# A change to a kernel

A Trainium2 kernel in raw Bass. Each change is traced through the code before it is run; then its result is given, and at the end why.

## The inputs

From the reference program:

~~~python
kernel_name = 'mk_seq_preln_d2_jaxref_r8_0a0efd'
~~~

The reference program's inputs, by name, type and shape:

~~~text
L0_attn_x: float32 [8, 256, 128]
L0_attn_qkv_w: float32 [384, 128]
L0_attn_qkv_b: float32 [384]
L0_attn_out_w: float32 [128, 128]
L0_attn_out_b: float32 [128]
L0_attn_decay_alpha: float32 [16]
L0_ffn_weight: float32 [128, 128]
L0_ffn_aux_weight1: float32 [128, 128]
L0_ffn_aux_weight2: float32 [128, 128]
L0_ffn_bias: float32 [128]
L1_attn_W_q: float32 [128, 128]
L1_attn_W_k: float32 [128, 128]
L1_attn_W_v: float32 [128, 128]
L1_attn_W_o: float32 [128, 128]
L1_attn_W_down_kv: float32 [128, 32]
L1_attn_W_up_k: float32 [32, 128]
L1_attn_W_up_v: float32 [32, 128]
L1_ffn_k0: bool [256, 512]
L1_ffn_k1: bool [512, 512]
L1_ffn_k2: bool [512, 128]
L1_ffn_s0: float32 []
L1_ffn_s1: float32 []
L1_ffn_s2: float32 []
~~~

## The kernel

This version passes the check below. Parts that the changes do not touch are left out, as marked.

~~~python
from contextlib import ExitStack
import concourse.bass as bass
from concourse import mybir
F32 = mybir.dt.float32
F16 = mybir.dt.float16
I32 = mybir.dt.int32
U32 = mybir.dt.uint32
U8 = mybir.dt.uint8
ACT = mybir.ActivationFunctionType
ALU = mybir.AluOpType
P = 128
B, T, D = 8, 256, 128
H, HD = 16, 8
ITEMS = 2 * B
QT = T // P
HALF = H // 2
FEAT = 512
EPS = 1e-5
LAMBDA = 0.01
M_QK = M_V = M_ACC = M_ATT = M_PROJ = M_OUT = 1
M_XN = M_FT = M_F0 = 0
M_MAX = (1, 0)
M_HID = (0, 0, 0, 1)
ROW_MAX = 96
ROW_POS = 97
K_SCORE, K_DIAG, K_OFF = 96, 97, 101
RING = 8
NEG_BIG = -3.0e38
ONE_ONE = 0x3C003C00
SCALE = (HD ** -0.5, D ** -0.5)
ORDER = [HALF * r + 2 * j + e for r in range(2) for e in range(2) for j in range(4)]
def layer_of(item):
    return item // B
def pairs(items):
    return items + max(0, items - B)
def build(nc, a):
    with ExitStack() as ctx:
        program(nc, ctx, a)
def program(nc, ctx, a):
    def sb(name, shape, dt=F32):
        return ctx.enter_context(nc.sbuf_tensor(name, shape, dt))
    def sem(name):
        return ctx.enter_context(nc.semaphore(name))
    def need(eng, semaphore, value):
        if value > 0:
            eng.wait_ge(semaphore, value)
# ... lines 47 to 69 left out
    ones_row = sb("ones_row", [1, P])
    eps_c = sb("eps_c", [P, QT])
    mhalf = sb("mhalf", [P, QT])
    al = sb("al", [P, H + 1])
    al_tmp = sb("al_tmp", [P, 4, H + 1])
    toe_i = sb("toe_i", [P, 3 * P], I32)
    toe = sb("toe", [P, 3 * P])
# ... lines 77 to 93 left out
    stack = sb("stack", [P, 2, 4, H, T], F16)
    vpad = sb("vpad", [P, 2, QT, H, 32])
    probs = sb("probs", [P, RING, QT, T])
# ... lines 97 to 99 left out
    parts = sb("parts", [P, 2, 4, T], F16)
    stats = sb("stats", [P, QT, 6])
    mv = sb("mv", [P, QT, 2])
    vpe = sb("vpe", [P, QT])
    rstd = sb("rstd", [P, QT])
    xn = sb("xn", [P, QT, D])
    xn_t = sb("xn_t", [P, 2, T])
    mx = sb("mx", [P, 2 * H])
    negmax = sb("negmax", [2 * HALF, 2, P], F16)
# ... lines 109 to 111 left out
    att_t = sb("att_t", [P, T])
    fstats = sb("fstats", [P, QT, 6])
    fmv = sb("fmv", [P, QT, 2])
    fvpe = sb("fvpe", [P, QT])
    frstd = sb("frstd", [P, QT])
    fxn = sb("fxn", [P, QT, D])
    fxn_t = sb("fxn_t", [P, T])
# ... lines 119 to 124 left out
    bank = [ctx.enter_context(nc.psum_tensor(f"bank{i}", [P, 512], F32)) for i in range(8)]
    ps_score, ps_main, ps_alt, ps_acc, ps_m = bank[0:2], bank[2:4], bank[4], bank[5], bank[6:8]
    def dram(name, shape):
        return nc.dram_tensor(name, shape, F16, kind="Internal").ap()
# ... lines 129 to 144 left out
    iota_ready = sem("iota_ready")
    const_ready = sem("const_ready")
    stack_zero = sem("stack_zero")
    stack_clear = sem("stack_clear")
    vpad_zero = sem("vpad_zero")
    w0_ps = sem("w0_ps")
    w0_sb = sem("w0_sb")
# ... lines 152 to 164 left out
    pos_loaded = sem("pos_loaded")
# ... lines 166 to 170 left out
    ln_stats = sem("ln_stats")
    ln_rstd = sem("ln_rstd")
    ln_xn = sem("ln_xn")
    xnt_ps = sem("xnt_ps")
    xnt_sb = sem("xnt_sb")
# ... lines 176 to 189 left out
    maxt_sb = sem("maxt_sb")
# ... lines 191 to 195 left out
    pv_done = sem("pv_done")
# ... lines 197 to 201 left out
    attt_sb = sem("attt_sb")
    proj_ps = sem("proj_ps")
    x_biased = sem("x_biased")
    x_attended = sem("x_attended")
    f_stats = sem("f_stats")
    f_rstd = sem("f_rstd")
    f_xn = sem("f_xn")
    ft_ps = sem("ft_ps")
# ... lines 210 to 213 left out
    f_lo = sem("f_lo")
    h_ps = sem("h_ps")
    h_sb = sem("h_sb")
    h_lo = sem("h_lo")
# ... lines 218 to 220 left out
    def x_item(item):
        b = item % B
        return x_sb[:, b * QT:(b + 1) * QT, :]
    proj = ((w0_t[:, 0, :], w0_t[:, 1, :], w0_t[:, 2, :], w0_t[:, 3, :]),
            (w1_raw[:, 0, :], w_eff[:, 0, :], w_eff[:, 1, :], w1_raw[:, 3, :]))
    def max_loads(groups):
        return 16 * groups + 16 * max(0, groups - 2 * B)
    def pe_weights(pe, step):
        if step == 0:
            pe.wait_ge(wkv_ready, 1)
            pe.transpose(ps_alt[:, 0:D], wkv[:, :], ident[:, :])
            pe.transpose(ps_alt[:, D:2 * D], ffn0_raw[:, 0, :], ident[:, :])
            mm = pe.matmul(ps_alt[0:1, 2 * D:3 * D], bias0_cols[:, 2:3], w0_t[:, 3, :], start=True, stop=True)
        elif step == 1:
            pe.wait_ge(wp_sb, 1)
            pe.matmul(ps_acc[0:32, 0:D], down_raw[:, :], wt2[:, 0, :], start=True, stop=True)
            pe.matmul(ps_acc[:, D:2 * D], ffn0_raw[:, 1, :], wt2[:, 1, :], start=True, stop=True)
            pe.wait_ge(brow_ready, 1)
            mm = pe.matmul(ps_acc[:, 2 * D:3 * D], ones_row[:, :], bias_row[:, :], start=True, stop=True)
        else:
            pe.wait_ge(wp_sb, 2)
            pe.matmul(ps_alt[:, 0:D], down_t[:, :], up_raw[:, 0, :], start=True, stop=True)
            pe.matmul(ps_alt[:, D:2 * D], down_t[:, :], up_raw[:, 1, :], start=True, stop=True)
            mm = pe.matmul(ps_alt[:, 2 * D:3 * D], wa_t[:, :], ffn0_raw[:, 2, :], start=True, stop=True)
        mm.then_inc(wp_ps, 1)
# ... lines 246 to 256 left out
    m_last = [None, None]
    def m_free(pe, m):
        if m_last[m] is not None:
            pe.wait_ge(*m_last[m])
    def pe_scores(pe, it, s):
        h, par = ORDER[s], it % 2
# ... lines 263 to 269 left out
    def pe_logits(pe, it, s):
        h, par = ORDER[s], it % 2
        c = 16 * it + s
        if s % HALF == 0:
            pe.wait_ge(max_loaded, max_loads(2 * it + s // HALF + 1))
            if layer_of(it):
                pe.wait_ge(ld_u[par][s // HALF], 96 * ((it - B) // 2 + 1))
        need(pe, probs_ready, c - 1)
        main = ps_main[s % 2]
        def key(v, rows, t):
            return stack[0:rows, par, v, h, t * P:(t + 1) * P]
        def query(v, rows, lo, hi):
            return stack[0:rows, par, v, h, lo:hi]
        if layer_of(it) == 0:
            if c == 0:
                pe.wait_ge(pos_loaded, 64)
                pe.wait_ge(al_id_ready, 1)
            for t in range(QT):
                o = 1 - t
                d0, f0 = t * T + t * P, t * T + o * P
                pe.matmul(main[:, d0:d0 + P], key(1, K_DIAG, t), query(0, K_DIAG, t * P, t * P + P), start=True, stop=False)
                pe.matmul(main[:, d0:d0 + P], dist16[:, :], al_id[:, 0, h, :], start=False, stop=False)
                pe.matmul(main[:, d0:d0 + P], dist16[:, :], al_id[:, 1, h, :], start=False, stop=True)
                mm = pe.matmul(main[:, f0:f0 + P], key(1, K_OFF, t), query(0, K_OFF, o * P, o * P + P), start=True, stop=True)
        else:
            pe.matmul(main[:, 0:T], key(1, K_DIAG, 0), query(0, K_DIAG, 0, T), start=True, stop=True)
            pe.matmul(main[:, T:2 * T], key(3, K_DIAG, 1), query(2, K_DIAG, 0, T), start=True, stop=True)
            need(pe, chosen, c - 16 * B)
            pe.matmul(ps_alt[:, 0:P], key(3, K_DIAG, 0), query(2, K_DIAG, 0, P), start=True, stop=True)
            mm = pe.matmul(ps_alt[:, P:2 * P], key(1, K_DIAG, 1), query(0, K_DIAG, P, T), start=True, stop=True)
        mm.then_inc(logits_ps, 1)
    def pe_pv(pe, it, g):
        need(pe, probs_ready, 16 * it + 4 * g + 4)
        if g == 0:
            need(pe, acc_ready, it)
            pe.wait_ge(v_sb, it + 1)
        r, e = g // 2, g % 2
        for t in range(QT):
            for j in range(4):
                mm = pe.matmul(ps_acc[32 * j:32 * j + 32, r * T:(r + 1) * T],
                               vpad[:, it % 2, t, HALF * r + 2 * j + e, :], probs[:, (4 * g + j) % RING, t, :],
                               start=(e == 0 and t == 0), stop=(e == 1 and t == 1))
        mm.then_inc(pv_done, 1)
    def pe_max_t(pe, it, half):
        pe.wait_ge(max_ready, 16 * it + 8 * half + 8)
        m = M_MAX[half]
        m_free(pe, m)
        pe.transpose(ps_m[m][0:16, 0:P], mx[:, 16 * half:16 * half + 16], ident[:, :]).then_inc(maxt_ps, 1)
        m_last[m] = (maxt_sb, 2 * it + half + 1)
    def pe_transpose_pair(pe, m, src):
        for t in range(QT):
            mm = pe.transpose(ps_m[m][:, t * P:(t + 1) * P], src[:, t, :], ident[:, :])
        return mm
    def pe_hidden(pe, it, g):
        m = M_HID[g]
        n1 = it - B
        if g == 0:
            pe.wait_ge(f_lo, n1 + 1)
        if g == 2:
            pe.wait_ge(h_lo, 4 * n1 + 2)
        m_free(pe, m)
        for j in range(2):
            k0 = (2 * (g % 2) + j) * P
            terms = [(w_ff0[:, k0:k0 + P], fx16[:, p, :]) for p in range(2)] if g < 2 else \
                    [(w_ff1[:, k, k0:k0 + P], fh[:, 0, p, k, :]) for k in range(4) for p in range(2)]
            for n, (w, v) in enumerate(terms):
                mm = pe.matmul(ps_m[m][:, j * T:(j + 1) * T], w, v, start=(n == 0), stop=(n == len(terms) - 1))
        mm.then_inc(h_ps, 1)
        m_last[m] = (h_sb, 4 * n1 + g + 1)
    def pe_iteration(pe, i):
        for s in range(H):
            if has(i):
                pe_scores(pe, i, s)
            if has(i - 1):
                pe_logits(pe, i - 1, s)
            if s == 0 and has(i - 1):
                pe_max_t(pe, i - 1, 1)
            if s % 4 == 1 and s > 1 and has(i - 1):
                pe_pv(pe, i - 1, s // 4 - 1)
            if s == 1 and has(i - 2):
                pe_pv(pe, i - 2, 3)
            if s == 1 and has(i + 1):
                pe.wait_ge(xnt_sb, i + 2)
                m_free(pe, M_QK)
                for w in range(2):
# ... lines 355 to 367 left out
                m_free(pe, M_FT)
                pe_transpose_pair(pe, M_FT, fxn).then_inc(ft_ps, 1)
                m_last[M_FT] = (ft_sb, i - 2)
            if s == 5 and has(i - 2):
                pe.wait_ge(acc_ready, i - 1)
                m_free(pe, M_ACC)
                for blk in range(4):
# ... lines 375 to 383 left out
                    mm = pe.matmul(out, ones_row[:, :], bf_row[:, :], start=False, stop=True)
                mm.then_inc(f0_ps, 1)
                m_last[M_F0] = (f0_tanh, i - 2)
            if s in (8, 10) and has(i - 3) and layer_of(i - 3) == 1:
                pe_hidden(pe, i - 3, (s - 8) // 2)
            if s == 7 and has(i - 2):
                pe.wait_ge(att_ready, i - 1)
                m_free(pe, M_ATT)
                pe_transpose_pair(pe, M_ATT, att).then_inc(attt_ps, 1)
                m_last[M_ATT] = (attt_sb, i - 1)
            if s == 9 and has(i):
                pe_max_t(pe, i, 0)
            if s == 11 and has(i - 2):
                pe.wait_ge(attt_sb, i - 1)
                m_free(pe, M_PROJ)
                for t in range(QT):
                    mm = pe.matmul(ps_m[M_PROJ][:, t * D:(t + 1) * D], att_t[:, t * P:(t + 1) * P],
                                   proj[layer_of(i - 2)][3], start=True, stop=True)
                mm.then_inc(proj_ps, 1)
                m_last[M_PROJ] = (x_attended, i - 1)
            if s == 12 and has(i + 2):
                pe.wait_ge(ln_xn, i + 3)
                m_free(pe, M_XN)
                pe_transpose_pair(pe, M_XN, xn).then_inc(xnt_ps, 1)
                m_last[M_XN] = (xnt_sb, i + 3)
            if s == 13 and has(i - 4) and layer_of(i - 4) == 1:
                pe.wait_ge(h_lo, 4 * (i - 3 - B))
                m_free(pe, M_OUT)
                for t in range(QT):
                    for n, (k, p) in enumerate([(k, p) for k in range(4) for p in range(2)]):
                        mm = pe.matmul(ps_m[M_OUT][:, t * D:(t + 1) * D], fh[:, 1, p, k, t * P:(t + 1) * P],
                                       w_ff2[:, k, :], start=(n == 0), stop=(n == 7))
                mm.then_inc(h2_ps, 1)
                m_last[M_OUT] = (out_ready, i - 3 - B)
            if s in (14, 15) and has(i - 3) and layer_of(i - 3) == 1:
                pe_hidden(pe, i - 3, s - 12)
            if i == 0 and s in (4, 6, 8):
                pe_weights(pe, s // 2 - 2)
    def dve_stats(dve, it, x, st, semaphore):
        for t in range(QT):
            dve.bn_stats(st[:, t, :], x[:, t, :]).then_inc(semaphore, 1)
    def dve_mean(dve, it, st, m, semaphore):
        dve.wait_ge(semaphore, 4 * it + 2)
        for t in range(QT):
            dve.bn_aggr(m[:, t, :], st[:, t, :]).then_inc(semaphore, 1)
    def dve_iteration(dve, i):
        for s in range(H):
# ... lines 431 to 454 left out
                    dve_mean(dve, f, fstats, fmv, f_stats)
            if has(i + 1):
                n = i + 1
                if s == 4:
                    if layer_of(n) == 0:
                        dve.wait_ge(qk_out, n + 1)
                    else:
                        dve.wait_ge(xf_scaled, 2 * (n - B) + 1)
                    need(dve, bounced, 48 * pairs(n))
                    dve.tensor_copy(parts[:, 0, 0:2, :], xf[:, 0:2, :]).then_inc(hi_ready, 1)
                if s == 7 and layer_of(n) == 1:
                    dve.wait_ge(xf_scaled, 2 * (n - B) + 2)
                    dve.tensor_copy(parts[:, 0, 2:4, :], xf[:, 2:4, :]).then_inc(hi_ready, 1)
            if has(i - 2):
                m = i - 2
                if s == 5:
                    dve.wait_ge(acct_ps, m + 1)
                    den = ps_m[M_ACC][:, :].rearrange("p (b j c) -> p b j c", b=4, c=16)
                    dve.reciprocal(rden[:, :, :], den[:, :, :, HD]).then_inc(rden_ready, 1)
# ... lines 474 to 478 left out
                        tt = dve.tensor_tensor(att[:, t, :].rearrange("p (r j c) -> p r j c", r=2, c=HD), num, rd,
                                               ALU.mult)
                    tt.then_inc(att_ready, 1)
                if s == 12:
                    dve.wait_ge(proj_ps, m + 1)
                    if layer_of(m) == 0:
                        dve.wait_ge(x_biased, m + 1)
                    dve.tensor_tensor(x_item(m), ps_m[M_PROJ][:, 0:T].rearrange("p (t d) -> p t d", t=QT), x_item(m),
                                      ALU.add).then_inc(x_attended, 1)
            if s == 14 and has(i - 4) and layer_of(i - 4) == 1:
                b = i - 4 - B
                dve.wait_ge(h2_ps, b + 1)
                if b >= 2:
# ... lines 492 to 494 left out
                                         op0=ALU.mult, op1=ALU.add).then_inc(out_ready, 1)
            if has(i + 2):
                n = i + 2
                if s == 7:
                    if n == 0:
                        dve.wait_ge(ld_x0, 16)
                    elif n == 1:
                        dve.wait_ge(ld_x, 16)
                    elif layer_of(n) == 1:
                        dve.wait_ge(x_ffn0, n - B + 1)
                    dve_stats(dve, n, x_item(n), stats, ln_stats)
                if s == 8:
                    need(dve, ln_xn, n)
                    dve_mean(dve, n, stats, mv, ln_stats)
            if i == 0 and s == 5:
# ... lines 510 to 512 left out
    def max_store(eng, it, half):
        eng.wait_ge(maxt_sb, 2 * it + half + 1)
        need(eng, max_loaded, max_loads(2 * it + half + 1 - 4))
        eng.dma_start(dmax[it % 2][half].rearrange("h (t q) -> (h t) q", t=QT), negmax[:, half, :]).then_inc(max_stored, 16)
    def max_load(eng, it, half):
        eng.wait_ge(max_stored, 16 * (2 * it + half + 1))
        for v in range(1 + layer_of(it)):
            eng.dma_start(stack[ROW_MAX:ROW_MAX + 1, it % 2, 2 * v, HALF * half:HALF * (half + 1), :],
                          dmax[it % 2][half:half + 1]).then_inc(max_loaded, 16)
    def act_max(act, it, half):
        act.wait_ge(maxt_ps, 2 * it + half + 1)
        need(act, max_stored, 16 * (2 * it + half - 1))
        act.activation(negmax[:, half, :], ps_m[M_MAX[half]][0:16, 0:P], ACT.Copy, scale=-1.0).then_inc(maxt_sb, 1)
    def act_hidden(act, it, g):
        n = 4 * (it - B) + g
        act.wait_ge(h_ps, n + 1)
        if g == 0:
            act.wait_ge(s2_ready, 1)
        need(act, h_lo, n - 1)
        if g in (0, 1):
            need(act, h_ps, 4 * (it - B))
        else:
            need(act, h2_ps, it - B)
        l = g // 2
        act.activation(fh[:, l, 0, 2 * (g % 2):2 * (g % 2) + 2, :],
                       ps_m[M_HID[g]][:, :].rearrange("p (k c) -> p k c", k=2), ACT.Relu,
                       scale=s2_cols[:, l:l + 1])
        act.activation(fr[:, g % 2, :], ps_m[M_HID[g]][:, :], ACT.Relu,
                       scale=s2_cols[:, l:l + 1]).then_inc(h_sb, 1)
    def act_iteration(act, i):
        for s in range(H):
            if has(i - 1):
                c = 16 * (i - 1) + s
# ... lines 546 to 553 left out
            if s == 0 and has(i - 1):
                act_max(act, i - 1, 1)
                max_store(act, i - 1, 1)
            if s == 0 and has(i - 4) and layer_of(i - 4) == 1:
                act_hidden(act, i - 4, 3)
            if s == 2 and has(i + 1):
                n = i + 1
                act.wait_ge(qk_ps, n + 1)
                if layer_of(n) == 0:
# ... lines 563 to 571 left out
                                   ACT.Copy).then_inc(qk_out, 1)
            if s == 2 and has(i - 1):
                max_load(act, i - 1, 1)
            if s == 2 and has(i - 2):
                act.wait_ge(pv_done, 4 * (i - 1))
                need(act, acct_ps, i - 2)
                act.activation(acc_sb[:, :], ps_acc[:, :], ACT.Copy).then_inc(acc_ready, 1)
# ... lines 579 to 585 left out
                for e in range(2):
                    cp = act.activation(dst[:, :, e, e, 0:HD], src[:, :, e, :], ACT.Copy)
                cp.then_inc(v_sb, 1)
            if s == 6 and has(i - 3):
                f = i - 3
                act.wait_ge(ft_ps, f + 1)
                if layer_of(f) == 0:
# ... lines 593 to 597 left out
                    need(act, h_ps, 4 * (f - B) - 2)
                    act.activation(fx16[:, 0, :], ps_m[M_FT][:, 0:T], ACT.Copy)
                act.activation(fxn_t[:, :], ps_m[M_FT][:, 0:T], ACT.Copy).then_inc(ft_sb, 1)
            if s == 8 and has(i - 2):
                act.wait_ge(attt_ps, i - 1)
                need(act, proj_ps, i - 2)
                act.activation(att_t[:, :], ps_m[M_ATT][:, 0:T], ACT.Copy).then_inc(attt_sb, 1)
# ... lines 605 to 607 left out
                act.activation(fth[:, :], ps_m[M_F0][:, 0:T], ACT.Tanh).then_inc(f0_tanh, 1)
            if s in (9, 11) and has(i - 3) and layer_of(i - 3) == 1:
                act_hidden(act, i - 3, (s - 9) // 2)
            if s == 10 and has(i):
                act_max(act, i, 0)
                max_store(act, i, 0)
            if s == 12 and has(i):
                max_load(act, i, 0)
            if s == 13 and has(i + 2):
                act.wait_ge(xnt_ps, i + 3)
                need(act, v_ps, i + 1)
                act.activation(xn_t[:, i % 2, :], ps_m[M_XN][:, 0:T], ACT.Copy).then_inc(xnt_sb, 1)
# ... lines 620 to 629 left out
                    cp = act.activation(al_id[:, p, h, :], ident[:, :], ACT.Copy, scale=alf[:, p, h:h + 1])
                if s == H - 1:
                    cp.then_inc(al_id_ready, 1)
    def pool_norm(pool, it, m, v, r, out, st_sem, r_sem, xn_sem, out_sem):
        pool.wait_ge(st_sem, 4 * (it + 1))
        need(pool, xn_sem, it)
        pool.tensor_tensor(v[:, :], m[:, :, 1], eps_c[:, :], ALU.add).then_inc(r_sem, 1)
        pool.wait_ge(r_sem, 2 * it + 1)
        pool.tensor_tensor(r[:, :], v[:, :], mhalf[:, :], ALU.pow).then_inc(r_sem, 1)
        pool.wait_ge(r_sem, 2 * it + 2)
        need(pool, out_sem, it)
        for t in range(QT):
            ts = pool.tensor_scalar(out[:, t, :], x_item(it)[:, t, :], m[:, t, 0:1], r[:, t:t + 1],
                                    ALU.subtract, ALU.mult)
        ts.then_inc(xn_sem, 1)
    def pool_low(pool, k, v):
        pool.wait_ge(hi_ready, k + 1)
        pool.tensor_tensor(parts[:, 1, v:v + 2, :], xf[:, v:v + 2, :], parts[:, 0, v:v + 2, :],
                           ALU.subtract).then_inc(lo_ready, 1)
    def pool_scale(pool, n, form):
        if form == 0:
            pool.wait_ge(qk_out, n + 1)
            if n == B:
                pool.wait_ge(tab1_ready, 1)
                pool.wait_ge(lo_ready, B)
        pool.tensor_tensor(xf[:, 2 * form:2 * form + 2, :], qk_sb[:, :, :], rowscale[:, 2 * form:2 * form + 2, :],
                           ALU.mult).then_inc(xf_scaled, 1)
    def pool_hidden(pool, it, g):
        n = 4 * (it - B) + g
        pool.wait_ge(h_sb, n + 1)
        l, k = g // 2, 2 * (g % 2)
        pool.tensor_tensor(fh[:, l, 1, k:k + 2, :], fr[:, g % 2, :].rearrange("p (k c) -> p k c", k=2),
                           fh[:, l, 0, k:k + 2, :], ALU.subtract).then_inc(h_lo, 1)
    def pool_norm_attention(pool, it):
        pool_norm(pool, it, mv, vpe, rstd, xn, ln_stats, ln_rstd, ln_xn, xnt_ps)
    def pool_bias(pool, it):
        if it == 0:
            pool.wait_ge(wp_sb, 2)
        pool.wait_ge(ln_xn, it + 1)
        pool.tensor_tensor(x_item(it), x_item(it), bias_bc[:, :].unsqueeze(1).to_broadcast([P, QT, D]),
                           ALU.add).then_inc(x_biased, 1)
    def pool_iteration(pool, i):
        f, n = i - 3, i + 1
        if has(f):
            pool_norm(pool, f, fmv, fvpe, frstd, fxn, f_stats, f_rstd, f_xn, ft_ps)
        if has(n):
            if layer_of(n) == 0:
                pool_low(pool, n, 0)
            else:
                pool_scale(pool, n, 0)
                pool_scale(pool, n, 1)
                pool_low(pool, pairs(n), 0)
        if has(i - 4) and layer_of(i - 4) == 1:
            pool_hidden(pool, i - 4, 3)
        if has(f) and layer_of(f) == 1:
            pool.wait_ge(ft_sb, f + 1)
            pool.tensor_tensor(fx16[:, 1, :], fxn_t[:, :], fx16[:, 0, :], ALU.subtract).then_inc(f_lo, 1)
        if has(n) and layer_of(n) == 1:
            pool_low(pool, pairs(n) + 1, 2)
        if has(i + 2):
            pool_norm_attention(pool, i + 2)
        if has(f) and layer_of(f) == 0:
            pool.wait_ge(f0_tanh, f + 1)
            pool.tensor_tensor(x_item(f), x_item(f), fth[:, :].rearrange("p (t d) -> p t d", t=QT),
                               ALU.add).then_inc(x_ffn0, 1)
        if has(f) and layer_of(f) == 1:
            pool_hidden(pool, f, 0)
            pool_hidden(pool, f, 1)
        if i == 0:
            pool_bias(pool, 0)
            pool_bias(pool, 1)
        if 2 <= i + 2 < B:
            pool_bias(pool, i + 2)
        if has(f) and layer_of(f) == 1:
            pool_hidden(pool, f, 2)
# ... lines 705 to 707 left out
        par = n % 2
        for half in range(2):
# ... lines 710 to 714 left out
    def sp_stack(sp, n, form, half):
        par = n % 2
        hs = slice(HALF * half, HALF * (half + 1))
        done = (ld_u if form else ld_l)[par][half]
        need(sp, logits_ps, 16 * (n - 2) + 8 * (half + 1))
        if form == 1 and n == B:
            sp.wait_ge(stack_clear, 4)
        for rep in range(2):
            sp.dma_start(stack[16 * rep:16 * rep + 16, par, 2 * form, hs, :],
                         dq[par][form, hs].rearrange("h p d t -> (p d) h t")).then_inc(done, 16)
# ... lines 725 to 747 left out
    def has(item):
        return 0 <= item < ITEMS
    LAST = ITEMS + 4
    block = ctx.enter_context(nc.Block())
    @block.sync
    def _(sp):
        sp.dma_start(x_sb[:, 0:QT, :], x_d[:, 0:QT, :]).then_inc(ld_x0, 16)
        sp.dma_start(w0_raw[:, 0:3, :], a["L0_attn_qkv_w"].rearrange("(n p) d -> p n d", p=P)).then_inc(ld_w0, 16)
        sp.dma_start(w0_raw[:, 3, :], a["L0_attn_out_w"]).then_inc(ld_w0, 16)
        sp.dma_start(bias0_rows[:, :], a["L0_attn_qkv_b"].rearrange("(n p) -> n p", p=P)).then_inc(ld_w0, 16)
        sp.wait_ge(al_zero, 1)
        sp.dma_start(al[:, 0:H], a["L0_attn_decay_alpha"].partition_broadcast(P)).then_inc(ld_alpha, 16)
        sp.dma_start(al[0:H, H:H + 1], a["L0_attn_decay_alpha"].rearrange("(h o) -> h o", o=1)).then_inc(ld_alpha, 16)
        sp.dma_start(x_sb[:, QT:, :], x_d[:, QT:, :]).then_inc(ld_x, 16)
        for n, name in enumerate(("L1_attn_W_q", "L1_attn_W_k", "L1_attn_W_v", "L1_attn_W_o")):
            sp.dma_start(w1_raw[:, n, :], a[name]).then_inc(ld_w1, 16)
        for n, name in enumerate(("L0_ffn_weight", "L0_ffn_aux_weight1", "L0_ffn_aux_weight2")):
            sp.dma_start(ffn0_raw[:, n, :], a[name]).then_inc(ld_w1, 16)
        sp.dma_start(down_raw[:, :], a["L1_attn_W_down_kv"]).then_inc(ld_w1, 16)
        sp.dma_start(up_raw[:, 0, :], a["L1_attn_W_up_k"]).then_inc(ld_w1, 16)
        sp.dma_start(up_raw[:, 1, :], a["L1_attn_W_up_v"]).then_inc(ld_w1, 16)
        sp_iteration(sp, -2)
        sp_iteration(sp, -1)
        for i in range(LAST):
            sp_iteration(sp, i)
        for p in range(2):
            sp.wait_ge(out_stored[p], 16 * B // 2)
    @block.gpsimd
    def _(pool):
        pool.memset(al[:, :], 0.0).then_inc(al_zero, 1)
        pool.memset(ident[:, :], 0.0).then_inc(id_ready, 1)
        pool.wait_ge(id_ready, 1)
        pool.affine_select(out=ident[:, :], in_=ident[:, :], compare_op=ALU.not_equal, fill=1.0, base=0,
                           pattern=[[-1, P]], channel_multiplier=1).then_inc(id_ready, 1)
        pool.iota(toe_i[:, :], [[-1, 3 * P]], base=P, channel_multiplier=1).then_inc(iota_ready, 1)
        pool.iota(cen_i[:, :], [[1, T]], base=-P, channel_multiplier=0).then_inc(iota_ready, 1)
        pool.memset(eps_c[:, :], EPS)
        pool.memset(mhalf[:, :], -0.5)
        pool.memset(ones_row[:, :], 1.0).then_inc(const_ready, 1)
        pool.wait_ge(const_ready, 1)
        pool_norm_attention(pool, 0)
        def clear(par, v, count):
            pool.memset(stack[0:ROW_MAX, par, v:v + 2, :, :].rearrange("p a h t -> p (a h t)").bitcast(U32),
                        0).then_inc(stack_zero, 1)
            pool.wait_ge(stack_zero, count)
            pool.memset(stack[ROW_MAX:P, par, v:v + 2, :, :].rearrange("p a h t -> p (a h t)").bitcast(U32),
                        ONE_ONE).then_inc(stack_clear, 1)
            pool.wait_ge(stack_clear, count)
        clear(0, 0, 1)
        pool.dma_start(bo_row[:, :], a["L0_attn_out_b"].rearrange("(o n) -> o n", o=1)).then_inc(ld_bias, 16)
        pool.dma_start(bf_row[:, :], a["L0_ffn_bias"].rearrange("(o n) -> o n", o=1)).then_inc(ld_bias, 16)
        pool.memset(vpad[:, :, :, :, :], 0.0).then_inc(vpad_zero, 1)
        pool.wait_ge(vpad_zero, 1)
        for e in range(2):
            ms = pool.memset(vpad[:, :, :, :, :].rearrange("p a t (g e) c -> p (a t g) e c", e=2)
                             [:, :, e, 16 * e + HD:16 * e + HD + 1], 1.0)
        ms.then_inc(const_ready, 1)
        pool_iteration(pool, -1)
        clear(1, 0, 2)
        pool.wait_ge(pos_ready, 1)
        pool.dma_start(dpos.rearrange("n h t -> h n t"), upos16[:, :, :]).then_inc(pos_stored, 16)
        pool.wait_ge(pos_stored, 16)
        for par in range(2):
            pool.dma_start(stack[ROW_POS:ROW_POS + 2, par, 0, :, :], dpos).then_inc(pos_loaded, 16)
            pool.dma_start(stack[ROW_POS + 2:ROW_POS + 4, par, 1, :, :], dpos).then_inc(pos_loaded, 16)
        for i in range(LAST):
            pool_iteration(pool, i)
            if 2 <= i < 4:
                clear(i - 2, 2, i + 1)
    @block.vector
    def _(dve):
        done = [0]
        def step(ins):
            done[0] += 1
            ins.then_inc(dve_setup, 1)
            dve.wait_ge(dve_setup, done[0])
# ... lines 824 to 880 left out
    def _(act):
        act.wait_ge(w0_ps, 1)
        act.activation(bias0_cols[:, :], ps_m[1][:, 0:3], ACT.Copy)
        act.activation(w0_t[:, :, :].rearrange("p n d -> p (n d)"), ps_m[0][:, :], ACT.Copy).then_inc(w0_sb, 1)
        act_iteration(act, -2)
        act.wait_ge(al_abs, 1)
        act.activation(al_tmp[:, 2, :], al_tmp[:, 1, :], ACT.Exp, scale=-1.0).then_inc(softplus, 1)
        act.wait_ge(softplus, 1)
        act.activation(al_tmp[:, 3, :], al_tmp[:, 2, :], ACT.Ln, bias=1.0).then_inc(softplus, 1)
        act_iteration(act, -1)
        for i in range(LAST):
            act_iteration(act, i)
            if i == 2:
                act.wait_ge(toe_min_ready, 1)
                act.activation(ratio[:, :], toe_min[:, :], ACT.Exp, scale=2 * LAMBDA)
                for v, sign in enumerate((-1, 1, 1, -1)):
                    ex = act.activation(rowscale[:, v, :], cen[:, :], ACT.Exp, scale=sign * LAMBDA)
                ex.then_inc(tab1_exp, 1)
                for n in range(3):
                    act.dma_start(s_cols[:, n:n + 1], a[f"L1_ffn_s{n}"].partition_broadcast(P)).then_inc(ld_s, 16)
                act.dma_start(bool_raw[:, 0:2 * FEAT].rearrange("p (n f) -> p n f", n=2),
                              a["L1_ffn_k0"].rearrange("(n p) f -> p n f", p=P)).then_inc(ld_bool, 16)
                act.dma_start(bool_raw[:, 2 * FEAT:6 * FEAT].rearrange("p (n f) -> p n f", n=4),
                              a["L1_ffn_k1"].rearrange("(n p) f -> p n f", p=P)).then_inc(ld_bool, 16)
                act.dma_start(bool_raw[:, 6 * FEAT:6 * FEAT + 4 * D].rearrange("p (n f) -> p n f", n=4),
                              a["L1_ffn_k2"].rearrange("(n p) f -> p n f", p=P)).then_inc(ld_bool, 16)
    @block.tensor
    def _(pe):
        pe.wait_ge(ld_w0, 48)
        pe.wait_ge(id_ready, 2)
        for n in range(4):
            pe.transpose(ps_m[0][:, n * D:(n + 1) * D], w0_raw[:, n, :], ident[:, :])
        pe.transpose(ps_m[1][:, 0:3], bias0_rows[:, :], ident[0:3, 0:3]).then_inc(w0_ps, 1)
        m_last[0] = m_last[1] = (w0_sb, 1)
        pe_iteration(pe, -2)
        pe_iteration(pe, -1)
        for i in range(LAST):
            pe_iteration(pe, i)
            if i == 0:
                pe.wait_ge(wp_sb, 3)
                pe.wait_ge(ld_bias, 32)
            if i == B + 2:
                pe.wait_ge(wff_ready, 7)
_INS = ['L0_attn_x', 'L0_attn_qkv_w', 'L0_attn_qkv_b', 'L0_attn_out_w', 'L0_attn_out_b', 'L0_attn_decay_alpha',
# ... lines 925 to 927 left out
def kernel(**inputs):
# ... lines 929 to 934 left out
    for name in _INS:
# ... lines 936 to 939 left out
        aps[name] = nc.dram_tensor(f"in_{name}_dram", v.shape, _mybir.dt.from_np(v.dtype), kind="ExternalInput").ap()
    aps["out"] = nc.dram_tensor("out_0_dram", (8, 256, 128), _mybir.dt.float32, kind="ExternalOutput").ap()
# ... lines 942 to 945 left out
~~~

## The check

Each version is built for the chip and then run in the instruction-level simulator with its race detector on. The run must end, and the outputs must be finite and agree with the reference within bounds. A version can fail by a data race, a semaphore race, a deadlock, NaN or inf, wrong values, a read of memory that it has not written, or a refusal by the build. The simulator fills memory that was never written with NaN and refuses most reads of bytes that still belong to an earlier tile.

## Change 1, to the kernel above

~~~diff
--- before.py
+++ after.py
@@ -17,9 +17,8 @@
 FEAT = 512
 EPS = 1e-5
 LAMBDA = 0.01
-M_QK = M_V = M_ACC = M_ATT = M_PROJ = M_OUT = 1
-M_XN = M_FT = M_F0 = 0
-M_MAX = (1, 0)
+M_QK = M_ACC = M_ATT = M_MAX = M_OUT = M_PROJ = M_XN = 1
+M_V = M_FT = M_F0 = 0
 M_HID = (0, 0, 0, 1)
 ROW_MAX = 96
 ROW_POS = 97
@@ -70,6 +69,7 @@
     ones_row = sb("ones_row", [1, P])
     eps_c = sb("eps_c", [P, QT])
     mhalf = sb("mhalf", [P, QT])
+    minus1 = sb("minus1", [P, QT])
     al = sb("al", [P, H + 1])
     al_tmp = sb("al_tmp", [P, 4, H + 1])
     toe_i = sb("toe_i", [P, 3 * P], I32)
@@ -100,7 +100,8 @@
     parts = sb("parts", [P, 2, 4, T], F16)
     stats = sb("stats", [P, QT, 6])
     mv = sb("mv", [P, QT, 2])
-    vpe = sb("vpe", [P, QT])
+    vpe = sb("vpe", [P, 2 * QT])
+    negmean = sb("negmean", [P, QT])
     rstd = sb("rstd", [P, QT])
     xn = sb("xn", [P, QT, D])
     xn_t = sb("xn_t", [P, 2, T])
@@ -112,7 +113,8 @@
     att_t = sb("att_t", [P, T])
     fstats = sb("fstats", [P, QT, 6])
     fmv = sb("fmv", [P, QT, 2])
-    fvpe = sb("fvpe", [P, QT])
+    fvpe = sb("fvpe", [P, 2 * QT])
+    fnegmean = sb("fnegmean", [P, QT])
     frstd = sb("frstd", [P, QT])
     fxn = sb("fxn", [P, QT, D])
     fxn_t = sb("fxn_t", [P, T])
@@ -145,6 +147,7 @@
     iota_ready = sem("iota_ready")
     const_ready = sem("const_ready")
     stack_zero = sem("stack_zero")
+    stack_ones = sem("stack_ones")
     stack_clear = sem("stack_clear")
     vpad_zero = sem("vpad_zero")
     w0_ps = sem("w0_ps")
@@ -298,21 +301,21 @@
             pe.matmul(ps_alt[:, 0:P], key(3, K_DIAG, 0), query(2, K_DIAG, 0, P), start=True, stop=True)
             mm = pe.matmul(ps_alt[:, P:2 * P], key(1, K_DIAG, 1), query(0, K_DIAG, P, T), start=True, stop=True)
         mm.then_inc(logits_ps, 1)
-    def pe_pv(pe, it, g):
+    def pe_pv(pe, it, g, t):
         need(pe, probs_ready, 16 * it + 4 * g + 4)
         if g == 0:
             need(pe, acc_ready, it)
             pe.wait_ge(v_sb, it + 1)
         r, e = g // 2, g % 2
-        for t in range(QT):
-            for j in range(4):
-                mm = pe.matmul(ps_acc[32 * j:32 * j + 32, r * T:(r + 1) * T],
-                               vpad[:, it % 2, t, HALF * r + 2 * j + e, :], probs[:, (4 * g + j) % RING, t, :],
-                               start=(e == 0 and t == 0), stop=(e == 1 and t == 1))
-        mm.then_inc(pv_done, 1)
+        for j in range(4):
+            mm = pe.matmul(ps_acc[32 * j:32 * j + 32, r * T:(r + 1) * T],
+                           vpad[:, it % 2, t, HALF * r + 2 * j + e, :], probs[:, (4 * g + j) % RING, t, :],
+                           start=(e == 0 and t == 0), stop=(e == 1 and t == 1))
+        if t == QT - 1:
+            mm.then_inc(pv_done, 1)
     def pe_max_t(pe, it, half):
         pe.wait_ge(max_ready, 16 * it + 8 * half + 8)
-        m = M_MAX[half]
+        m = M_MAX
         m_free(pe, m)
         pe.transpose(ps_m[m][0:16, 0:P], mx[:, 16 * half:16 * half + 16], ident[:, :]).then_inc(maxt_ps, 1)
         m_last[m] = (maxt_sb, 2 * it + half + 1)
@@ -320,22 +323,24 @@
         for t in range(QT):
             mm = pe.transpose(ps_m[m][:, t * P:(t + 1) * P], src[:, t, :], ident[:, :])
         return mm
-    def pe_hidden(pe, it, g):
+    def pe_hidden(pe, it, g, tiles):
         m = M_HID[g]
         n1 = it - B
-        if g == 0:
-            pe.wait_ge(f_lo, n1 + 1)
-        if g == 2:
-            pe.wait_ge(h_lo, 4 * n1 + 2)
-        m_free(pe, m)
-        for j in range(2):
+        if tiles[0] == 0:
+            if g == 0:
+                pe.wait_ge(f_lo, n1 + 1)
+            if g == 2:
+                pe.wait_ge(h_lo, 4 * n1 + 2)
+            m_free(pe, m)
+        for j in tiles:
             k0 = (2 * (g % 2) + j) * P
             terms = [(w_ff0[:, k0:k0 + P], fx16[:, p, :]) for p in range(2)] if g < 2 else \
                     [(w_ff1[:, k, k0:k0 + P], fh[:, 0, p, k, :]) for k in range(4) for p in range(2)]
             for n, (w, v) in enumerate(terms):
                 mm = pe.matmul(ps_m[m][:, j * T:(j + 1) * T], w, v, start=(n == 0), stop=(n == len(terms) - 1))
-        mm.then_inc(h_ps, 1)
-        m_last[m] = (h_sb, 4 * n1 + g + 1)
+        if tiles[-1] == 1:
+            mm.then_inc(h_ps, 1)
+            m_last[m] = (h_sb, 4 * n1 + g + 1)
     def pe_iteration(pe, i):
         for s in range(H):
             if has(i):
@@ -344,11 +349,11 @@
                 pe_logits(pe, i - 1, s)
             if s == 0 and has(i - 1):
                 pe_max_t(pe, i - 1, 1)
-            if s % 4 == 1 and s > 1 and has(i - 1):
-                pe_pv(pe, i - 1, s // 4 - 1)
-            if s == 1 and has(i - 2):
-                pe_pv(pe, i - 2, 3)
-            if s == 1 and has(i + 1):
+            if s % 4 in (1, 2) and s > 2 and has(i - 1):
+                pe_pv(pe, i - 1, s // 4 - 1, s % 4 - 1)
+            if s in (1, 2) and has(i - 2):
+                pe_pv(pe, i - 2, 3, s - 1)
+            if s == 2 and has(i + 1):
                 pe.wait_ge(xnt_sb, i + 2)
                 m_free(pe, M_QK)
                 for w in range(2):
@@ -368,7 +373,9 @@
                 m_free(pe, M_FT)
                 pe_transpose_pair(pe, M_FT, fxn).then_inc(ft_ps, 1)
                 m_last[M_FT] = (ft_sb, i - 2)
-            if s == 5 and has(i - 2):
+            if s in (4, 5) and has(i - 4) and layer_of(i - 4) == 1:
+                pe_hidden(pe, i - 4, 3, [s - 4])
+            if s == 7 and has(i - 2):
                 pe.wait_ge(acc_ready, i - 1)
                 m_free(pe, M_ACC)
                 for blk in range(4):
@@ -384,29 +391,16 @@
                     mm = pe.matmul(out, ones_row[:, :], bf_row[:, :], start=False, stop=True)
                 mm.then_inc(f0_ps, 1)
                 m_last[M_F0] = (f0_tanh, i - 2)
-            if s in (8, 10) and has(i - 3) and layer_of(i - 3) == 1:
-                pe_hidden(pe, i - 3, (s - 8) // 2)
-            if s == 7 and has(i - 2):
+            if s in (8, 11) and has(i - 3) and layer_of(i - 3) == 1:
+                pe_hidden(pe, i - 3, (s - 8) // 3, [0, 1])
+            if s == 9 and has(i - 2):
                 pe.wait_ge(att_ready, i - 1)
                 m_free(pe, M_ATT)
                 pe_transpose_pair(pe, M_ATT, att).then_inc(attt_ps, 1)
                 m_last[M_ATT] = (attt_sb, i - 1)
-            if s == 9 and has(i):
+            if s == 10 and has(i):
                 pe_max_t(pe, i, 0)
-            if s == 11 and has(i - 2):
-                pe.wait_ge(attt_sb, i - 1)
-                m_free(pe, M_PROJ)
-                for t in range(QT):
-                    mm = pe.matmul(ps_m[M_PROJ][:, t * D:(t + 1) * D], att_t[:, t * P:(t + 1) * P],
-                                   proj[layer_of(i - 2)][3], start=True, stop=True)
-                mm.then_inc(proj_ps, 1)
-                m_last[M_PROJ] = (x_attended, i - 1)
-            if s == 12 and has(i + 2):
-                pe.wait_ge(ln_xn, i + 3)
-                m_free(pe, M_XN)
-                pe_transpose_pair(pe, M_XN, xn).then_inc(xnt_ps, 1)
-                m_last[M_XN] = (xnt_sb, i + 3)
-            if s == 13 and has(i - 4) and layer_of(i - 4) == 1:
+            if s == 11 and has(i - 4) and layer_of(i - 4) == 1:
                 pe.wait_ge(h_lo, 4 * (i - 3 - B))
                 m_free(pe, M_OUT)
                 for t in range(QT):
@@ -415,8 +409,21 @@
                                        w_ff2[:, k, :], start=(n == 0), stop=(n == 7))
                 mm.then_inc(h2_ps, 1)
                 m_last[M_OUT] = (out_ready, i - 3 - B)
+            if s == 13 and has(i - 2):
+                pe.wait_ge(attt_sb, i - 1)
+                m_free(pe, M_PROJ)
+                for t in range(QT):
+                    mm = pe.matmul(ps_m[M_PROJ][:, t * D:(t + 1) * D], att_t[:, t * P:(t + 1) * P],
+                                   proj[layer_of(i - 2)][3], start=True, stop=True)
+                mm.then_inc(proj_ps, 1)
+                m_last[M_PROJ] = (x_attended, i - 1)
+            if s == 14 and has(i + 2):
+                pe.wait_ge(ln_xn, i + 3)
+                m_free(pe, M_XN)
+                pe_transpose_pair(pe, M_XN, xn).then_inc(xnt_ps, 1)
+                m_last[M_XN] = (xnt_sb, i + 3)
             if s in (14, 15) and has(i - 3) and layer_of(i - 3) == 1:
-                pe_hidden(pe, i - 3, s - 12)
+                pe_hidden(pe, i - 3, 2, [s - 14])
             if i == 0 and s in (4, 6, 8):
                 pe_weights(pe, s // 2 - 2)
     def dve_stats(dve, it, x, st, semaphore):
@@ -455,19 +462,19 @@
                     dve_mean(dve, f, fstats, fmv, f_stats)
             if has(i + 1):
                 n = i + 1
-                if s == 4:
+                if s == 6:
                     if layer_of(n) == 0:
                         dve.wait_ge(qk_out, n + 1)
                     else:
                         dve.wait_ge(xf_scaled, 2 * (n - B) + 1)
                     need(dve, bounced, 48 * pairs(n))
                     dve.tensor_copy(parts[:, 0, 0:2, :], xf[:, 0:2, :]).then_inc(hi_ready, 1)
-                if s == 7 and layer_of(n) == 1:
+                if s == 8 and layer_of(n) == 1:
                     dve.wait_ge(xf_scaled, 2 * (n - B) + 2)
                     dve.tensor_copy(parts[:, 0, 2:4, :], xf[:, 2:4, :]).then_inc(hi_ready, 1)
             if has(i - 2):
                 m = i - 2
-                if s == 5:
+                if s == 7:
                     dve.wait_ge(acct_ps, m + 1)
                     den = ps_m[M_ACC][:, :].rearrange("p (b j c) -> p b j c", b=4, c=16)
                     dve.reciprocal(rden[:, :, :], den[:, :, :, HD]).then_inc(rden_ready, 1)
@@ -479,13 +486,13 @@
                         tt = dve.tensor_tensor(att[:, t, :].rearrange("p (r j c) -> p r j c", r=2, c=HD), num, rd,
                                                ALU.mult)
                     tt.then_inc(att_ready, 1)
-                if s == 12:
+                if s == 13:
                     dve.wait_ge(proj_ps, m + 1)
                     if layer_of(m) == 0:
                         dve.wait_ge(x_biased, m + 1)
                     dve.tensor_tensor(x_item(m), ps_m[M_PROJ][:, 0:T].rearrange("p (t d) -> p t d", t=QT), x_item(m),
                                       ALU.add).then_inc(x_attended, 1)
-            if s == 14 and has(i - 4) and layer_of(i - 4) == 1:
+            if s == 12 and has(i - 4) and layer_of(i - 4) == 1:
                 b = i - 4 - B
                 dve.wait_ge(h2_ps, b + 1)
                 if b >= 2:
@@ -495,7 +502,7 @@
                                          op0=ALU.mult, op1=ALU.add).then_inc(out_ready, 1)
             if has(i + 2):
                 n = i + 2
-                if s == 7:
+                if s == 9:
                     if n == 0:
                         dve.wait_ge(ld_x0, 16)
                     elif n == 1:
@@ -503,7 +510,7 @@
                     elif layer_of(n) == 1:
                         dve.wait_ge(x_ffn0, n - B + 1)
                     dve_stats(dve, n, x_item(n), stats, ln_stats)
-                if s == 8:
+                if s == 10:
                     need(dve, ln_xn, n)
                     dve_mean(dve, n, stats, mv, ln_stats)
             if i == 0 and s == 5:
@@ -522,7 +529,7 @@
     def act_max(act, it, half):
         act.wait_ge(maxt_ps, 2 * it + half + 1)
         need(act, max_stored, 16 * (2 * it + half - 1))
-        act.activation(negmax[:, half, :], ps_m[M_MAX[half]][0:16, 0:P], ACT.Copy, scale=-1.0).then_inc(maxt_sb, 1)
+        act.activation(negmax[:, half, :], ps_m[M_MAX][0:16, 0:P], ACT.Copy, scale=-1.0).then_inc(maxt_sb, 1)
     def act_hidden(act, it, g):
         n = 4 * (it - B) + g
         act.wait_ge(h_ps, n + 1)
@@ -539,6 +546,13 @@
                        scale=s2_cols[:, l:l + 1])
         act.activation(fr[:, g % 2, :], ps_m[M_HID[g]][:, :], ACT.Relu,
                        scale=s2_cols[:, l:l + 1]).then_inc(h_sb, 1)
+    def act_norm(act, it, nm, r, out, r_sem, xn_sem, out_sem):
+        act.wait_ge(r_sem, 3 * (it + 1))
+        need(act, out_sem, it)
+        for t in range(QT):
+            cp = act.activation(out[:, t, :], x_item(it)[:, t, :], ACT.Identity, bias=nm[:, t:t + 1],
+                                scale=r[:, t:t + 1])
+        cp.then_inc(xn_sem, 1)
     def act_iteration(act, i):
         for s in range(H):
             if has(i - 1):
@@ -554,9 +568,9 @@
             if s == 0 and has(i - 1):
                 act_max(act, i - 1, 1)
                 max_store(act, i - 1, 1)
-            if s == 0 and has(i - 4) and layer_of(i - 4) == 1:
-                act_hidden(act, i - 4, 3)
-            if s == 2 and has(i + 1):
+            if s == 3 and has(i - 3):
+                act_norm(act, i - 3, fnegmean, frstd, fxn, f_rstd, f_xn, ft_ps)
+            if s == 3 and has(i + 1):
                 n = i + 1
                 act.wait_ge(qk_ps, n + 1)
                 if layer_of(n) == 0:
@@ -572,7 +586,7 @@
                                    ACT.Copy).then_inc(qk_out, 1)
             if s == 2 and has(i - 1):
                 max_load(act, i - 1, 1)
-            if s == 2 and has(i - 2):
+            if s == 3 and has(i - 2):
                 act.wait_ge(pv_done, 4 * (i - 1))
                 need(act, acct_ps, i - 2)
                 act.activation(acc_sb[:, :], ps_acc[:, :], ACT.Copy).then_inc(acc_ready, 1)
@@ -586,6 +600,8 @@
                 for e in range(2):
                     cp = act.activation(dst[:, :, e, e, 0:HD], src[:, :, e, :], ACT.Copy)
                 cp.then_inc(v_sb, 1)
+            if s == 5 and has(i - 4) and layer_of(i - 4) == 1:
+                act_hidden(act, i - 4, 3)
             if s == 6 and has(i - 3):
                 f = i - 3
                 act.wait_ge(ft_ps, f + 1)
@@ -598,7 +614,7 @@
                     need(act, h_ps, 4 * (f - B) - 2)
                     act.activation(fx16[:, 0, :], ps_m[M_FT][:, 0:T], ACT.Copy)
                 act.activation(fxn_t[:, :], ps_m[M_FT][:, 0:T], ACT.Copy).then_inc(ft_sb, 1)
-            if s == 8 and has(i - 2):
+            if s == 10 and has(i - 2):
                 act.wait_ge(attt_ps, i - 1)
                 need(act, proj_ps, i - 2)
                 act.activation(att_t[:, :], ps_m[M_ATT][:, 0:T], ACT.Copy).then_inc(attt_sb, 1)
@@ -608,12 +624,14 @@
                 act.activation(fth[:, :], ps_m[M_F0][:, 0:T], ACT.Tanh).then_inc(f0_tanh, 1)
             if s in (9, 11) and has(i - 3) and layer_of(i - 3) == 1:
                 act_hidden(act, i - 3, (s - 9) // 2)
-            if s == 10 and has(i):
+            if s == 12 and has(i + 2):
+                act_norm(act, i + 2, negmean, rstd, xn, ln_rstd, ln_xn, xnt_ps)
+            if s == 11 and has(i):
                 act_max(act, i, 0)
                 max_store(act, i, 0)
-            if s == 12 and has(i):
+            if s == 13 and has(i):
                 max_load(act, i, 0)
-            if s == 13 and has(i + 2):
+            if s == 14 and has(i + 2):
                 act.wait_ge(xnt_ps, i + 3)
                 need(act, v_ps, i + 1)
                 act.activation(xn_t[:, i % 2, :], ps_m[M_XN][:, 0:T], ACT.Copy).then_inc(xnt_sb, 1)
@@ -630,18 +648,15 @@
                     cp = act.activation(al_id[:, p, h, :], ident[:, :], ACT.Copy, scale=alf[:, p, h:h + 1])
                 if s == H - 1:
                     cp.then_inc(al_id_ready, 1)
-    def pool_norm(pool, it, m, v, r, out, st_sem, r_sem, xn_sem, out_sem):
+    def pool_norm(pool, it, m, v, nm, r, st_sem, r_sem, xn_sem):
         pool.wait_ge(st_sem, 4 * (it + 1))
         need(pool, xn_sem, it)
-        pool.tensor_tensor(v[:, :], m[:, :, 1], eps_c[:, :], ALU.add).then_inc(r_sem, 1)
-        pool.wait_ge(r_sem, 2 * it + 1)
-        pool.tensor_tensor(r[:, :], v[:, :], mhalf[:, :], ALU.pow).then_inc(r_sem, 1)
-        pool.wait_ge(r_sem, 2 * it + 2)
-        need(pool, out_sem, it)
-        for t in range(QT):
-            ts = pool.tensor_scalar(out[:, t, :], x_item(it)[:, t, :], m[:, t, 0:1], r[:, t:t + 1],
-                                    ALU.subtract, ALU.mult)
-        ts.then_inc(xn_sem, 1)
+        pool.tensor_tensor(v[:, QT:2 * QT], m[:, :, 0], minus1[:, :], ALU.mult)
+        pool.tensor_tensor(v[:, 0:QT], m[:, :, 1], eps_c[:, :], ALU.add).then_inc(r_sem, 1)
+        pool.wait_ge(r_sem, 3 * it + 1)
+        pool.tensor_tensor(r[:, :], v[:, 0:QT], mhalf[:, :], ALU.pow).then_inc(r_sem, 1)
+        pool.wait_ge(r_sem, 3 * it + 2)
+        pool.tensor_tensor(nm[:, :], v[:, QT:2 * QT], r[:, :], ALU.mult).then_inc(r_sem, 1)
     def pool_low(pool, k, v):
         pool.wait_ge(hi_ready, k + 1)
         pool.tensor_tensor(parts[:, 1, v:v + 2, :], xf[:, v:v + 2, :], parts[:, 0, v:v + 2, :],
@@ -661,7 +676,7 @@
         pool.tensor_tensor(fh[:, l, 1, k:k + 2, :], fr[:, g % 2, :].rearrange("p (k c) -> p k c", k=2),
                            fh[:, l, 0, k:k + 2, :], ALU.subtract).then_inc(h_lo, 1)
     def pool_norm_attention(pool, it):
-        pool_norm(pool, it, mv, vpe, rstd, xn, ln_stats, ln_rstd, ln_xn, xnt_ps)
+        pool_norm(pool, it, mv, vpe, negmean, rstd, ln_stats, ln_rstd, ln_xn)
     def pool_bias(pool, it):
         if it == 0:
             pool.wait_ge(wp_sb, 2)
@@ -671,19 +686,20 @@
     def pool_iteration(pool, i):
         f, n = i - 3, i + 1
         if has(f):
-            pool_norm(pool, f, fmv, fvpe, frstd, fxn, f_stats, f_rstd, f_xn, ft_ps)
+            pool_norm(pool, f, fmv, fvpe, fnegmean, frstd, f_stats, f_rstd, f_xn)
         if has(n):
             if layer_of(n) == 0:
                 pool_low(pool, n, 0)
             else:
                 pool_scale(pool, n, 0)
                 pool_scale(pool, n, 1)
-                pool_low(pool, pairs(n), 0)
-        if has(i - 4) and layer_of(i - 4) == 1:
-            pool_hidden(pool, i - 4, 3)
         if has(f) and layer_of(f) == 1:
             pool.wait_ge(ft_sb, f + 1)
             pool.tensor_tensor(fx16[:, 1, :], fxn_t[:, :], fx16[:, 0, :], ALU.subtract).then_inc(f_lo, 1)
+        if has(n) and layer_of(n) == 1:
+            pool_low(pool, pairs(n), 0)
+        if has(i - 4) and layer_of(i - 4) == 1:
+            pool_hidden(pool, i - 4, 3)
         if has(n) and layer_of(n) == 1:
             pool_low(pool, pairs(n) + 1, 2)
         if has(i + 2):
@@ -718,7 +734,7 @@
         done = (ld_u if form else ld_l)[par][half]
         need(sp, logits_ps, 16 * (n - 2) + 8 * (half + 1))
         if form == 1 and n == B:
-            sp.wait_ge(stack_clear, 4)
+            sp.wait_ge(stack_clear, 6)
         for rep in range(2):
             sp.dma_start(stack[16 * rep:16 * rep + 16, par, 2 * form, hs, :],
                          dq[par][form, hs].rearrange("h p d t -> (p d) h t")).then_inc(done, 16)
@@ -783,17 +799,21 @@
         pool.iota(cen_i[:, :], [[1, T]], base=-P, channel_multiplier=0).then_inc(iota_ready, 1)
         pool.memset(eps_c[:, :], EPS)
         pool.memset(mhalf[:, :], -0.5)
+        pool.memset(minus1[:, :], -1.0)
         pool.memset(ones_row[:, :], 1.0).then_inc(const_ready, 1)
         pool.wait_ge(const_ready, 1)
         pool_norm_attention(pool, 0)
-        def clear(par, v, count):
-            pool.memset(stack[0:ROW_MAX, par, v:v + 2, :, :].rearrange("p a h t -> p (a h t)").bitcast(U32),
-                        0).then_inc(stack_zero, 1)
-            pool.wait_ge(stack_zero, count)
-            pool.memset(stack[ROW_MAX:P, par, v:v + 2, :, :].rearrange("p a h t -> p (a h t)").bitcast(U32),
-                        ONE_ONE).then_inc(stack_clear, 1)
-            pool.wait_ge(stack_clear, count)
-        clear(0, 0, 1)
+        def clear(par, v, value):
+            return pool.memset(stack[:, par, v, :, :].rearrange("p h t -> p (h t)").bitcast(U32), value)
+        def clear_l(par):
+            clear(par, 0, 0).then_inc(stack_zero, 1)
+            pool.wait_ge(stack_zero, par + 1)
+            pool.memset(stack[ROW_MAX:P, par, 0, :, :].rearrange("p h t -> p (h t)").bitcast(U32),
+                        ONE_ONE).then_inc(stack_ones, 1)
+            pool.wait_ge(stack_ones, par + 1)
+            clear(par, 1, ONE_ONE).then_inc(stack_clear, 1)
+        clear_l(0)
+        pool_iteration(pool, -1)
         pool.dma_start(bo_row[:, :], a["L0_attn_out_b"].rearrange("(o n) -> o n", o=1)).then_inc(ld_bias, 16)
         pool.dma_start(bf_row[:, :], a["L0_ffn_bias"].rearrange("(o n) -> o n", o=1)).then_inc(ld_bias, 16)
         pool.memset(vpad[:, :, :, :, :], 0.0).then_inc(vpad_zero, 1)
@@ -802,18 +822,18 @@
             ms = pool.memset(vpad[:, :, :, :, :].rearrange("p a t (g e) c -> p (a t g) e c", e=2)
                              [:, :, e, 16 * e + HD:16 * e + HD + 1], 1.0)
         ms.then_inc(const_ready, 1)
-        pool_iteration(pool, -1)
-        clear(1, 0, 2)
+        clear_l(1)
         pool.wait_ge(pos_ready, 1)
         pool.dma_start(dpos.rearrange("n h t -> h n t"), upos16[:, :, :]).then_inc(pos_stored, 16)
         pool.wait_ge(pos_stored, 16)
+        pool.wait_ge(stack_clear, 2)
         for par in range(2):
             pool.dma_start(stack[ROW_POS:ROW_POS + 2, par, 0, :, :], dpos).then_inc(pos_loaded, 16)
             pool.dma_start(stack[ROW_POS + 2:ROW_POS + 4, par, 1, :, :], dpos).then_inc(pos_loaded, 16)
         for i in range(LAST):
             pool_iteration(pool, i)
-            if 2 <= i < 4:
-                clear(i - 2, 2, i + 1)
+            if 2 <= i < 6:
+                clear(i // 2 - 1, 2 + i % 2, ONE_ONE if i % 2 else 0).then_inc(stack_clear, 1)
     @block.vector
     def _(dve):
         done = [0]
~~~

### Trace

1. Hunks in order.
   - Bank constants: QK, ACC, ATT, MAX, OUT, PROJ, XN on `ps_m[1]`; V, FT, F0 on `ps_m[0]`; M_HID stays (0,0,0,1).
   - New `minus1`, `negmean`, `fnegmean`; `vpe`/`fvpe` widened to [P,4]; new `stack_ones`.
   - `pe_pv` split by t; `pe_hidden` split by tile; `act_max` on M_MAX.
   - PE steps move: QK 1→2, ACC 5→7, ATT 7→9, MAX(0) 9→10, hidden g1 10→11, g3 to steps 4,5 of the next iteration, g2 over 14,15, OUT 13→11, PROJ 11→13, XN 12→14.
   - DVE and ACT steps shift to match. Normalisation goes from Pool to `act_norm`; the `r_sem` stride becomes 3.
   - Pool puts the `fx16` low part before `pool_low`; the clears are rewritten and `sp` waits for 6; `pool_iteration(-1)` moves ahead of the vpad memset.

2. Banks. Can PE overwrite bank 1 before its reader ends? Each printed user calls `m_free(pe, m)`, which waits on the previous user's `m_last`. In a late iteration bank 1 goes MAX(0), QK(2), hidden3(4,5), ACC(7), ATT(9), MAX(10), OUT(11), PROJ(13), XN(14). Nothing falls between the two tiles of hidden 3, and tile 1 is what sets `m_last`. Bank 0 holds g0(8), g1(11), g2(14,15) plus V, FT and F0; XN at 14 is in the other bank. The V block and some `m_last` lines are left out, so they are not judged.

3. Split accumulation. `pe_pv` at s=5,6 gives g=0,t=0/1; 9,10 gives g=1; 13,14 gives g=2; s=1,2 of the next iteration gives g=3. Per quadrant j, `start` is set only at e==0,t==0 and the other three matmuls accumulate. The Trainium skill's PSUM page says `first_mm` clears a whole bank × quadrant. Does r=1's start harm r=0? r=0 has stopped after g=1 and data is not cleared. `pe_weights` step 1 writes `ps_acc` at i=0, s=6, where `has(-1)` is false. In the hidden groups tile 1 starts only after tile 0's chain has stopped. Each is sound.

4. Ring and accumulator. PV g=0 at PE step 5 needs `acc_ready` ≥ i-1, made at ACT step 3 from `pv_done` 4(i-1), which PE step 2 raises. No cycle. Group 0 needs the first four probs, and ACT's slot reuse at step 8 would need g=0, finished at PE step 6. PE's logits up to 6 need only `probs_ready` up to step 4. The slot wait itself is left out.

5. Normalisation counts. For it=0, r_sem goes 1 (eps add), 2 (pow), 3 (negmean). Waits are 3it+1, 3it+2 and ACT's 3(it+1); for it=15 they are 46, 47, 48. Is `v[:, QT:2*QT]` complete when read? It is the instruction before the one raising 3it+1. The skill's GPSIMD page warns that cores do not synchronise, but the semaphore fires when all eight finish the second instruction, and each core does its share of the first one earlier. Each core also reads only its own partitions. Arithmetic: x·r + (−mean·r) equals (x−mean)·r.

6. Overwrites. `mv` is rewritten after `need(dve, ln_xn, n)`; `ln_xn` is raised by ACT after r_sem 3n, so Pool has read `mv`. `negmean` and `rstd` are rewritten after `need(pool, xn_sem, it)`, after ACT's reads. `xn` is rewritten after `need(act, out_sem, it)`. ACT reads `x_item(it)` with no load wait of its own, but r_sem follows Pool's statistics wait, which follows DVE's `ld_x0`, `ld_x` or `x_ffn0` wait. `pool_bias` writes x after `ln_xn` it+1, hence after ACT's read. Bias and scale are [P,1] SBUF operands, which ScalarE takes.

7. Start. ACT -2 step 12 needs r_sem 3 from `pool_norm_attention(pool, 0)`; PE step 14 transposes; ACT step 14 raises xnt_sb 1; PE -1 step 2 does QK; ACT step 3 raises qk_out 1; DVE step 6 raises hi_ready 1; Pool -1 continues. Its second half needs ln_stats 8 (DVE steps 9,10) and ln_xn 1. Does any of that need vpad, now cleared later? On the printed lines, no. The V copy sits after the qk copy in ACT's text, its step being left out.

8. Pool blocked by ACT. `pool_bias(2)` in iteration 0 waits for ln_xn 3, ACT 0 step 12, which needs `pool_norm_attention(2)`, issued earlier in the same Pool iteration. The same form holds for i=5, item 7. No circle.

9. Steady layer 1, i=12. PE 4,5 hidden(8,3) needs bank 1 from QK, freed by ACT 3. ACT 5 raises h_sb 4. Pool order is norm, scales, fx16 (ft_sb, ACT 6), low(0) (DVE 6), hidden3, low(2) (DVE 8). PE 8 needs f_lo; PE 11 issues g1, then OUT, whose m_free needs ACT 11's `act_max`. ACT 11 first does hidden g1, already issued by PE before OUT. DVE 12 takes OUT, PE 13 PROJ, DVE 13 adds it, PE 14 XN after ACT 12. Forward only. The last trip, i=19, still covers hidden(15,3) and OUT for item 15.

10. Hidden buffers. Group 0 of item i-3 overwrites `fh[:,0]` at ACT 9 after h_ps 4(i-3-B), which includes g3 at PE 5. `fx16` at ACT 6 needs g1 of the previous item, PE 11 of the previous iteration. `fr` is covered by h_lo n-1. Group 3's own `h_lo` is already met by g2's wait on the same queue.

11. Clears. Forms 0/1: v=0 is zero then ones from row 96; v=1 is all ones. Form 2 is now all zero, form 3 all ones. Does a key of one in unused rows 0–95 add anything? The matching query row is zero and one is finite, so no. Row 96 of v=2 is loaded by `max_load` before K_DIAG=97 reads it; rows above are read only in layer 0. Position rows 97–100 keep ones opposite: v=1 97,98 and v=0 99,100.

12. Clear counts: 1 and 2 from `clear_l`, then i=2..5 give 3..6, matching `wait_ge(stack_clear, 6)` at item 8. The dropped Pool wait is replaced by `wait_ge(stack_clear, 2)` before the position DMAs. `stack_zero` and `stack_ones` order v=0's overlapping memsets. All increments come from one queue.

13. Weighing. No printed line gives a fault. The riskiest access is `act_norm` reading `x_item` and `negmean` on another engine; `act.wait_ge(r_sem, 3 * (it + 1))` closes it, with `need(pool, xn_sem, it)` for reuse. The residual risk is in the left-out V and FT steps on bank 0. The forecast is a pass.

Verdict before the run: it passes the check (chance of passing: 82 in 100).

### Result

The version passed the check.

## Why change 1 passed

A near version failed with a data race:

~~~text
RaceCondition: Single-core race (core 0)
WRITE(stack) without proper synchronization with prior op WRITE(stack) which is Pool instruction #34, but this WRITE is only synchronized with Pool instructions through #33. The current op is SDMA packets on SWDGE queue 0 (qPoolDynamic) engines 0,1 (#6 on engine 0).
Prior Instruction I-631 :  PL Memset wait:S[stack_ones]>=2 out=[dt.uint32@stack_set+10240:[[16384, 128], [1, 2048]]] mode=Const constant=1006648320  update:S[stack_clear]++1
[cut]
~~~

From that version to this one:

~~~diff
--- before.py
+++ after.py
@@ -827,4 +827,5 @@
         pool.dma_start(dpos.rearrange("n h t -> h n t"), upos16[:, :, :]).then_inc(pos_stored, 16)
         pool.wait_ge(pos_stored, 16)
+        pool.wait_ge(stack_clear, 2)
         for par in range(2):
             pool.dma_start(stack[ROW_POS:ROW_POS + 2, par, 0, :, :], dpos).then_inc(pos_loaded, 16)
~~~

The easiest place to break is the rewritten clear. `clear_l` ends with `clear(par, 1, ONE_ONE).then_inc(stack_clear, 1)` and no wait, where the old `clear` ended with `pool.wait_ge(stack_clear, count)`. This memset covers all 128 partitions of form 1. The position DMAs then write rows 99 and 100 of that form, through `stack[ROW_POS + 2:ROW_POS + 4, par, 1, :, :]`.

The near version lacks only `pool.wait_ge(stack_clear, 2)`. Its message names the memset I-631, Pool #34, which waits `S[stack_ones]>=2` and increments `stack_clear`. Offset 10240 in uint32 is (1·4 + 1)·2048, so parity 1, form 1; the constant 1006648320 is 0x3C003C00. The DMA was synchronised with Pool only through #33, likely the ones memset behind `stack_ones`. The message does not print the DMA's destination; the likely one is the form 1 position write for parity 1.

Waiting on `pos_stored` covers only the DRAM store. Being issued later on Pool does not put this DMA after the memset, so a wait or an explicit drain is needed between them; that the issue order does not do it rests on the message. Both `clear_l` increments come from Pool, so the value 2 means both form 1 memsets are complete. In the earlier passing kernel the wait inside `clear` did this. The later four clears reach 6, which `sp.wait_ge(stack_clear, 6)` requires before the form 2/3 loads.

The trace in hindsight. The forecast was right. Step 12 decided it: it noticed the dropped wait and named `wait_ge(stack_clear, 2)` before the position DMAs. Its counts hold: 1 and 2, then 3 to 6.

Step 12 is false in "`stack_zero` and `stack_ones` order v=0's overlapping memsets". Form 0 has two memsets per parity, and `stack_zero` alone orders them; `stack_ones` orders the second before what follows, the form 1 memset and the DMAs. Step 13 named `act_norm` as the riskiest access, while the near run puts the tight spot at the position DMAs.

The pass settles, for the simulator, the doubt left on the omitted V and FT steps. Steps 2, 4 and 7 touched left-out lines and said so, except that step 9's "freed by ACT 3" rests on an unseen `m_last`. Nothing was run on a chip.

To carry over. When a clearing helper loses its trailing wait or its memset grows to more partitions, check that each DMA issued afterwards into those bytes is ordered after the last memset on them, by a wait (direct or through other engines) or an explicit drain; for the position DMAs here that is a wait on the last memset's own semaphore, at the count all such memsets reach.
